# A change to a kernel

A Trainium2 kernel in raw Bass. Each change is traced through the code before it is run; then its result is given, and at the end why.

## The inputs

From the reference program:

~~~python
kernel_name = 'mk_audio_tower_d1_tok_audfeat512_r4_48f5ca'
~~~

The reference program's inputs, by name, type and shape:

~~~text
x: float32 [4, 32, 750]
L0_tok_W_ve: float32 [128, 32]
L0_tok_b_ve: float32 [128]
L0_tok_W_lin: float32 [128, 128]
L0_tok_b_lin: float32 [128]
L0_attn_basis: float32 [128, 128]
L0_attn_shared_q_w: float32 [128, 128]
L0_attn_shared_k_w: float32 [128, 128]
L0_attn_v_coeffs: float32 [128, 128]
L0_attn_o_coeffs: float32 [128, 128]
L0_attn_decay_logits: float32 [4]
L0_attn_out_scale: float32 []
L0_ffn_W1: float32 [128, 128]
L0_ffn_b1: float32 [128]
L0_ffn_W2: float32 [128, 128]
L0_ffn_b2: float32 [128]
~~~

## The kernel

This version passes the check below. Parts that the changes do not touch are left out, as marked.

~~~python
from contextlib import ExitStack
import concourse.bass as bass
from concourse import mybir
F32 = mybir.dt.float32
F32R = mybir.dt.float32r
ALU = mybir.AluOpType
ACT = mybir.ActivationFunctionType
B, CH, T = 4, 32, 750
D = 128
H, HD = 4, 32
C = 125
NC = T // C
W4 = B * C
STK = 3 * CH + 2
# ... lines 15 to 21 stand in the diff
          W1, b1, W2, b2, out):
    with ExitStack() as ctx:
        def sb(name, shape, dt=F32):
            return ctx.enter_context(nc.sbuf_tensor(name, shape, dt))
        def sem(name):
            return ctx.enter_context(nc.semaphore(name))
        IC = sb("ident_and_centring", [D, 2, D])
        ident, centre = IC[:, 0, :], IC[:, 1, :]
        block_mask = sb("block_mask", [D, H, HD])
        lo_rows = sb("lo_rows", [STK, 1])
# ... lines 32 to 36 left out
        wqk = sb("wqk", [D, 2 * D])
        w_basis = sb("w_basis", [D, D])
        w_vc = sb("w_vc", [D, D])
        w_oc = sb("w_oc", [D, D])
        w_1 = sb("w_1", [D, D])
        w_2 = sb("w_2", [D, D])
# ... lines 43 to 49 left out
        basis_ct = sb("basis_ct", [D, STK])
        tr4 = sb("tr4", [D, 4, D])
        w2_T = sb("w2_T", [D, D])
        o_T = sb("o_T", [D, D])
        w_hi = sb("w_hi", [STK, 4 * D], F32R)
        w_stk = sb("w_stk", [STK, 4 * D], F32R)
        Q0, K0, V0, H0 = 0, D, 2 * D, 3 * D
        gram = sb("gram", [D, 3, B, CH])
        gram_lin = sb("gram_lin", [D, 3])
# ... lines 59 to 74 stand in the diff
        keep = sb("keep", [D, T])
        last10 = sb("last10", [D, 1])
        s_lr = sb("s_lr", [D, T])
        s_rl = sb("s_rl", [D, T])
        z = sb("z", [D, T])
        z_hi = sb("z_hi", [D, T], F32R)
        z_lo = sb("z_lo", [D, T], F32R)
        z_stk = sb("z_stk", [STK, NC, B, C], F32R)
        quad = sb("quad", [D, 3, T])
# ... lines 84 to 94 left out
        k_dec = bufs("k_dec", [C, B, D])
# ... lines 96 to 98 left out
        q_dec = bufs("q_dec", [D, B, C])
# ... lines 100 to 102 left out
        state_m = bufs("state_m", [D, B, D])
        h2 = bufs("h2", [C, B, D])
        h2_b = bufs("h2_b", [C, B, D])
# ... lines 106 to 109 left out
        xn = bufs("xn", [C, B, D])
        xT = bufs("xT", [D, B, C])
        gT = bufs("gT", [D, B, C])
        y = bufs("y", [C, B, D])
        kv_ps = ctx.enter_context(nc.psum_tensor("kv_ps", [128, 1024], F32))
        hx_ps, qr_ps, kf_ps, f2_ps, s0_ps, s1_ps = (
            ctx.enter_context(nc.psum_tensor(n, [128, 512], F32))
            for n in ("hx_ps", "qr_ps", "kf_ps", "f2_ps", "s0_ps", "s1_ps"))
        st_ps, at_ps = kv_ps[:, 0:512], kv_ps[:, 512:1024]
        sc_ps = [s0_ps, s1_ps]
        gram3 = at_ps[:, 0:3 * STK].rearrange("p (a b) -> p a b", a=3)
        x_in, lin_in, ve_in, bl_in, qk_in, bas_in, vo_in, f_in, row_in, dec_in = (
            sem(n) for n in ("x_in", "lin_in", "ve_in", "bl_in", "qk_in", "bas_in", "vo_in", "f_in",
                             "row_in", "dec_in"))
        pool_c, pool_pw, dv_c = sem("pool_c"), sem("pool_pw"), sem("dv_c")
# ... lines 125 to 131 stand in the diff
        linT_ps, linT_ok, hrep_ps, projT_ps, projT_ok, qkrep_ps, qkT_ps, qkT_ok = (
            sem(n) for n in ("linT_ps", "linT_ok", "hrep_ps", "projT_ps", "projT_ok", "qkrep_ps",
                             "qkT_ps", "qkT_ok"))
        bct_ps, bct_ok, tr4_ps, tr4_ok, w2T_ps, w2T_ok, vo_ps, oT_ok = (
            sem(n) for n in ("bct_ps", "bct_ok", "tr4_ps", "tr4_ok", "w2T_ps", "w2T_ok", "vo_ps", "oT_ok"))
        rep_ok, kz_ok, whi_h, whi_qk, whi_v = (sem(n) for n in ("rep_ok", "kz_ok", "whi_h", "whi_qk", "whi_v"))
        whi_ok, wstk_ok = sem("whi_ok"), sem("wstk_ok")
        gram_ps, gramc_ps, gram_ok, gramc_ok = (
            sem(n) for n in ("gram_ps", "gramc_ps", "gram_ok", "gramc_ok"))
        z_ok, zhi_ok, zlo_ok, zstk_v, zstk_d, zstk_a, zone_ok = (
            sem(n) for n in ("z_ok", "zhi_ok", "zlo_ok", "zstk_v", "zstk_d", "zstk_a", "zone_ok"))
        quad_ps, quad_ok, ss_ps, ss_ok, pw_ok, scale_ok, stat_v = (
            sem(n) for n in ("quad_ps", "quad_ok", "ss_ps", "ss_ok", "pw_ok", "scale_ok", "stat_v"))
        (qkT_s, qT_ok, kT_ok, kv_s, kd_ok, vs_ok, h_s, h_ok, score_s, prob_ok, qd_ok, rT_s, rT_ok, st_s, st_ok,
         stm_ok, at_s, h2_ok, bn_ok, mv_ok, ve2_ok, rstd2_ok, xn_ok, xT_s, xT_ok, f1_s, gT_ok, h2b_ok, f2_s,
         y_ok) = (
            sem(n) for n in ("qkT_s", "qT_ok", "kT_ok", "kv_s", "kd_ok", "vs_ok", "h_s", "h_ok", "score_s",
                             "prob_ok", "qd_ok", "rT_s", "rT_ok", "st_s", "st_ok", "stm_ok", "at_s", "h2_ok",
                             "bn_ok", "mv_ok", "ve2_ok", "rstd2_ok", "xn_ok", "xT_s", "xT_ok", "f1_s", "gT_ok",
                             "h2b_ok", "f2_s", "y_ok"))
        out_ok = [sem(f"out_ok{n}") for n in range(NBUF)]
# ... lines 153 to 180 stand in the diff
            pool.memset(BL[:, :], 0.0).then_inc(bl0_ok, 1)
            pool.wait_ge(pool_c, 1)
            pool.affine_select(out=ident, in_=ident, compare_op=ALU.not_equal, fill=1.0, base=0,
                               pattern=[[-1, D]], channel_multiplier=1).then_inc(ident_ok, 1)
            pool.wait_ge(ident_ok, 1)
            pool.tensor_scalar(centre, ident, -1.0 / D, None, ALU.add).then_inc(centre_ok, 1)
            pool.dma_start(lg_row[:, :], logits.unsqueeze(0).broadcast_to([C, H])).then_inc(dec_in, 16)
            pool.dma_start(lg_col[:, :], logits.unsqueeze(1).unsqueeze(2).broadcast_to([H, HD, 1]))\
                .then_inc(dec_in, 16)
# ... lines 190 to 203 stand in the diff
            pool.wait_ge(f_in, 32)
            for w in (w_1, w_2):
                pool.affine_select(out=w[:, :], in_=w[:, :], compare_op=ALU.is_ge, fill=0.0, base=0,
                                   pattern=[[-1, D]], channel_multiplier=1).then_inc(tril_ok, 1)
            pool.wait_ge(tril_ok, 2)
            pool.memset(z_stk[3 * CH:STK, :, :, :].bitcast(F32), 1.0).then_inc(zone_ok, 1)
            pool.wait_ge(zone_ok, 1)
            pool.memset(kT[0][:, :, :, :], 0.0).then_inc(kz_ok, 1)
            pool.wait_ge(mask_ok, 1)
# ... lines 213 to 241 stand in the diff
                    if i >= NBUF:
                        pool.wait_ge(rT_s, i - NBUF + 2)
                    pool.tensor_tensor(state_m[n][:, :, :], state[n][:, :, :],
                                       block_mask[:, :, :].rearrange("p h d -> p (h d)").unsqueeze(1)
                                       .broadcast_to([D, B, D]), ALU.mult).then_inc(stm_ok, 1)
                pool.wait_ge(mv_ok, B * (i + 1))
                pool.tensor_scalar(ve2[n][:, :], mv[n][:, :, 1], EPS_LN, None, ALU.add).then_inc(ve2_ok, 1)
# ... lines 249 to 253 left out
                if i >= NBUF:
                    pool.wait_ge(y_ok, i - NBUF + 1)
                pool.tensor_tensor(h2_b[n][:, :, :], h2[n][:, :, :],
                                   b2_row[:, :].unsqueeze(1).broadcast_to([C, B, D]), ALU.add)\
                    .then_inc(h2b_ok, 1)
        @block.scalar
# ... lines 260 to 269 stand in the diff
            act.activation(proj_T[:, 0, :], hx_ps[:, 0:STK], ACT.Copy).then_inc(projT_ok, 1)
            act.wait_ge(hrep_ps, 1)
# ... lines 272 to 277 stand in the diff
            act.activation(tr4[:, :, :].rearrange("p a b -> p (a b)"), s0_ps[:, :], ACT.Copy)\
                .then_inc(tr4_ok, 1)
            act.wait_ge(vo_ps, 1)
            act.activation(w_hi[:, V0:H0], f2_ps[0:STK, 0:D], ACT.Copy).then_inc(whi_v, 1)
            act.wait_ge(zhi_ok, 1)
            for b in range(B):
                act.activation(z_stk[2 * CH:3 * CH, NC - 1, b, :],
                               z_hi[CH * b:CH * b + CH, (NC - 1) * C:T].bitcast(F32), ACT.Copy)\
# ... lines 286 to 288 left out
            act.activation(o_T[:, :], kv_ps[:, 0:D], ACT.Copy, scale=osc[:, 0:1]).then_inc(oT_ok, 1)
            act.wait_ge(w2T_ps, 1)
            act.activation(w2_T[:, :], s0_ps[:, 0:D], ACT.Copy).then_inc(w2T_ok, 1)
            def q_out(i):
                act.wait_ge(qkT_s, 2 * i + 1)
                if i >= NBUF:
                    act.wait_ge(qd_ok, i - NBUF)
                    act.wait_ge(score_s, H * (i - NBUF + 1))
                act.activation(qT[i % NBUF][:, :, :].rearrange("p b t -> p (b t)"), qr_ps[:, 0:W4], ACT.Copy)\
                    .then_inc(qT_ok, 1)
            def k_out(i):
                act.wait_ge(qkT_s, 2 * i + 2)
                if i < 2:
                    act.wait_ge(kz_ok, i + 1)
                else:
                    act.wait_ge(score_s, H * (i - 1))
                for h in range(H):
                    rows = slice(h * HD, (h + 1) * HD)
                    act.activation(kT[i % 2][rows, h, :, :].rearrange("p b t -> p (b t)"), kf_ps[rows, 0:W4],
                                   ACT.Copy).then_inc(kT_ok, 1)
            def h_out(i):
# ... lines 310 to 312 left out
                act.activation(h_tok[i % NBUF][:, :, :].rearrange("p b f -> p (b f)"), hx_ps[0:C, :], ACT.Copy)\
                    .then_inc(h_ok, 1)
            def r_out(i):
                act.wait_ge(rT_s, i + 1)
                if i >= NBUF:
# ... lines 318 to 369 stand in the diff
            dve.memset(lo_rows[:, :], 0.0).then_inc(lo_ok, 1)
# ... lines 371 to 376 stand in the diff
            dve.wait_ge(ve_in, 32)
            dve.tensor_scalar(VE[:, 0:3 * CH].rearrange("p (a c) -> p a c", a=3),
                              ve_raw[:, 0:CH].unsqueeze(1).broadcast_to([D, 3, CH]), 0.5 * ALPHA, None,
                              ALU.mult).then_inc(ve_ok, 1)
            dve.tensor_copy(VE[:, 3 * CH:STK], ve_raw[:, CH:CH + 1].broadcast_to([D, 2])).then_inc(ve_ok, 1)
            dve.wait_ge(x_in, 16)
            dve.tensor_tensor(xd[:, 1:T], xt[:, 1:T], xt[:, 0:T - 1], ALU.subtract).then_inc(dv_c, 1)
            dve.wait_ge(dv_c, 3)
            dve.tensor_scalar(last10[:, :], xd[:, T - 1:T], 1.0 / ALPHA, None, ALU.mult).then_inc(dv_c, 1)
            dve.tensor_tensor_scan(s_lr[:, :], keep[:, :], xd[:, :], 0.0, ALU.mult, ALU.add).then_inc(dv_c, 1)
            dve.wait_ge(dv_c, 4)
# ... lines 388 to 398 stand in the diff
                    dve.tensor_copy(z_stk[part * CH:(part + 1) * CH, NC - 1, b, :],
                                    src[CH * b:CH * b + CH, (NC - 1) * C:T].bitcast(F32)).then_inc(zstk_v, 1)
            def stack_w(ps, c0, c1, hi_ok):
                dve.wait_ge(hi_ok, 1)
                dve.scalar_tensor_tensor(out=w_stk[:, c0:c1], in0=w_hi[:, c0:c1].bitcast(F32),
                                         scalar=lo_rows[:, 0:1], in1=ps, op0=ALU.mult, op1=ALU.add)\
                    .then_inc(wstk_ok, 1)
# ... lines 406 to 414 stand in the diff
            dve.wait_ge(qkT_ok, 1)
            dve.wait_ge(projT_ok, 1)
# ... lines 417 to 428 stand in the diff
                dve.tensor_tensor(gram[:, a, :, :], gram3[:, a, 0:CH].unsqueeze(1).broadcast_to([D, B, CH]),
                                  block_mask[:, :, :], ALU.mult).then_inc(gram_ok, 1)
            dve.tensor_scalar(gram_lin[:, :], gram3[:, :, 3 * CH], 2.0, None, ALU.mult).then_inc(gram_ok, 1)
            dve.tensor_scalar(gram_c[:, 0:1], at_ps[0:C, 3 * STK:3 * STK + 1], 1.0 / D, EPS_LN, ALU.mult, ALU.add)\
                .then_inc(gram_ok, 1)
            dve.tensor_copy(gram_c[:, 1:3], at_ps[0:C, 3 * STK + 1:3 * STK + 3]).then_inc(gram_ok, 1)
            def quads(half):
                first = 3 * (1 - half)
                for a in range(3):
                    dve.wait_ge(quad_ps, first + a + 1)
                    dve.scalar_tensor_tensor(out=quad[:, a, half * HALF:(half + 1) * HALF],
                                             in0=quad_bank[half][a][:, 0:HALF], scalar=gram_lin[:, a:a + 1],
                                             in1=z[:, half * HALF:(half + 1) * HALF], op0=ALU.add,
                                             op1=ALU.mult).then_inc(quad_ok, 1)
            def sums(half):
                dve.wait_ge(ss_ps, 2 - half)
                for a in range(3):
                    at = (half * 3 + a) * HC * B
                    dve.tensor_scalar(ss[:, a, half, :], hx_ps[0:C, at:at + HC * B], gram_c[:, a:a + 1],
                                      EPS_LN if a == 0 else 0.0, ALU.add, ALU.max).then_inc(ss_ok, 1)
            def scales(half):
                k = 5 * (1 - half)
                dve.wait_ge(pw_ok, 2 - half)
                dve.reciprocal(rstd[:, half, :], nrm[:, 0, half, :]).then_inc(stat_v, 1)
                dve.wait_ge(stat_v, k + 1)
                rb = rstd[:, half, :].unsqueeze(1).broadcast_to([C, 2, HC * B])
                dve.tensor_tensor(nrm2[:, :, half, :], nrm[:, 1:3, half, :], rb, ALU.mult).then_inc(stat_v, 1)
# ... lines 456 to 459 left out
                dve.reciprocal(rec[:, :, half, :], nrm2[:, :, half, :]).then_inc(stat_v, 1)
                dve.wait_ge(stat_v, k + 4)
                dve.tensor_tensor(sc_qk[:, :, half, :], rec[:, :, half, :], rb, ALU.mult).then_inc(stat_v, 1)
# ... lines 463 to 465 left out
            kv = kv_ps[0:C, :].rearrange("p (b f) -> p b f", b=B)
            def probs(i, h):
                if h == 0 and i == 0:
                    dve.wait_ge(dmask_ok, 1)
                if h == 0 and i >= 2:
                    dve.wait_ge(rT_s, i - 1)
                dve.wait_ge(score_s, H * i + h + 1)
                dve.tensor_tensor(prob[i % 2][:, h, :, :],
                                  sc_ps[h % 2][0:C, 0:W4].rearrange("p (b t) -> p b t", b=B),
                                  dmask[:, h, :].unsqueeze(1).broadcast_to([C, B, C]), ALU.mult)\
                    .then_inc(prob_ok, 1)
            def keys(i):
# ... lines 478 to 490 stand in the diff
                dve.wait_ge(scale_ok, 1 if c >= HC else 2)
                if i >= NBUF:
                    dve.wait_ge(rT_s, i - NBUF + 1)
                dve.tensor_tensor(v_sc[n][:, :, :], kv[:, :, D:2 * D],
                                  sc_v[:, c // HC, (c % HC) * B:(c % HC) * B + B].unsqueeze(2)
                                  .broadcast_to([C, B, D]), ALU.mult).then_inc(vs_ok, 1)
            def carry_on(i):
                dve.wait_ge(st_s, i + 1)
                new = state[i % NBUF][:, :, :].rearrange("p b f -> p (b f)")
                if i >= NBUF:
                    dve.wait_ge(stm_ok, i - NBUF + 1)
                if i == 0:
# ... lines 503 to 520 stand in the diff
                dve.wait_ge(h_ok, i + 1)
                if i >= NBUF:
                    dve.wait_ge(h2b_ok, i - NBUF + 1)
                for b in range(B):
                    at = (c % HC) * B + b
                    dve.scalar_tensor_tensor(out=h2[n][:, b, :], in0=at_ps[0:C, b * D:(b + 1) * D],
                                             scalar=sc_qk[:, 0, c // HC, at:at + 1],
                                             in1=h_tok[n][:, b, :], op0=ALU.mult, op1=ALU.add)\
# ... lines 529 to 535 left out
            def normed(i):
                n = i % NBUF
                dve.wait_ge(rstd2_ok, i + 1)
                if i >= NBUF:
                    dve.wait_ge(xT_s, i - NBUF + 1)
# ... lines 541 to 549 stand in the diff
            scales(1)
            values(0)
            probs(0, 3)
            quads(0)
            carry_on(0)
            sums(0)
            residual(0)
            scales(0)
# ... lines 558 to 575 stand in the diff
            pe.wait_ge(centre_ok, 1)
            pe.matmul(kv_ps[:, 0:2 * D], w_lin[:, :], IC[:, :, :].rearrange("p a b -> p (a b)"),
                      start=True, stop=True).then_inc(linT_ps, 1)
# ... lines 579 to 581 left out
            pe.matmul(hx_ps[:, 0:STK], lin_T[:, D:2 * D], VE[:, :], start=True, stop=False)
            pe.matmul(hx_ps[:, 0:STK], centre, BL[:, :], start=False, stop=True).then_inc(projT_ps, 1)
            pe.matmul(s1_ps[0:STK, 0:D], VE[:, :], lin_T[:, 0:D], start=True, stop=False)
            pe.matmul(s1_ps[0:STK, 0:D], BL[:, :], ident, start=False, stop=True).then_inc(hrep_ps, 1)
            pe.wait_ge(projT_ok, 1)
            pe.wait_ge(qk_in, 32)
# ... lines 588 to 595 left out
            pe.wait_ge(vo_in, 32)
            pe.wait_ge(tril_ok, 2)
            for j, w in enumerate((w_vc, w_oc, w_basis, w_1)):
                ins = pe.transpose(s0_ps[:, j * D:(j + 1) * D], w[:, :], ident)
            ins.then_inc(tr4_ps, 1)
# ... lines 601 to 604 left out
            pe.matmul(kv_ps[:, 0:D], tr4[:, 1, :], tr4[:, 2, :], start=True, stop=True).then_inc(vo_ps, 1)
            pe.transpose(s0_ps[:, 0:D], w_2[:, :], ident).then_inc(w2T_ps, 1)
            def forms():
# ... lines 608 to 611 left out
                for a in range(3):
                    ins = pe.matmul(at_ps[0:C, 3 * STK + a:3 * STK + a + 1],
                                    proj_T[:, a, 3 * CH:3 * CH + 1].broadcast_to([D, C]),
                                    proj_T[:, a, 3 * CH:3 * CH + 1], start=True, stop=True)
                ins.then_inc(gram_ps, 1)
            def quads(half):
                if half == 1:
                    pe.wait_ge(gram_ok, 6)
                    pe.wait_ge(qT_ok, 1)
                    pe.wait_ge(kT_ok, H)
                    pe.wait_ge(wstk_ok, 3)
                else:
                    pe.wait_ge(prob_ok, 3)
                    pe.wait_ge(quad_ok, 3)
                for a in range(3):
                    pe.matmul(quad_bank[half][a][:, 0:HALF], gram[:, a, :, :].rearrange("p b c -> p (b c)"),
                              z[:, half * HALF:(half + 1) * HALF], start=True, stop=True).then_inc(quad_ps, 1)
            def sums(half):
                if half == 1:
# ... lines 631 to 634 left out
                for a in range(3):
                    pe.wait_ge(quad_ok, 3 * (1 - half) + a + 1)
                    for c in range(HC):
                        at = ((half * 3 + a) * HC + c) * B
                        first = half * HALF + c * C
# ... lines 640 to 656 stand in the diff
                    pe.wait_ge(oT_ok, 1)
                    pe.wait_ge(wstk_ok, 3)
                else:
                    pe.wait_ge(st_ok, i)
                for b in range(B):
# ... lines 662 to 665 left out
                    ins = pe.matmul(kv_ps[0:C, b * 2 * D:(b + 1) * 2 * D], z_stk[:, c, b, :],
                                    w_stk[:, K0:K0 + 2 * D], start=True, stop=True)
                    if b % 2:
                        ins.then_inc(kv_s, 1)
            def project_h(i):
# ... lines 671 to 673 left out
                if i > 1:
                    pe.wait_ge(xT_ok, i - 1)
                for b in range(B):
                    ins = pe.matmul(hx_ps[0:C, b * D:(b + 1) * D], z_stk[:, c, b, :],
                                    w_stk[:, H0:H0 + D], start=True, stop=True)
                ins.then_inc(h_s, 1)
            def score(i, h):
                if h == 0:
                    pe.wait_ge(qT_ok, i + 1)
                    if i == 0:
                        pe.wait_ge(w2T_ok, 1)
                pe.wait_ge(kT_ok, H * i + h + 1)
                if H * i + h >= 2:
                    pe.wait_ge(prob_ok, H * i + h - 1)
                for b in range(B):
# ... lines 689 to 702 stand in the diff
                        pe.wait_ge(prob_ok, H * (i + 1))
                    for h in range(H):
                        cols = slice(h * HD, (h + 1) * HD)
                        ins = pe.matmul(qr_ps[cols, b * C:(b + 1) * C], v_sc[n][:, b, cols],
                                        prob[i % 2][:, h, b, :], start=(i == 0 and b == 0),
                                        stop=(b == B - 1), skip_group_check=True)
                ins.then_inc(rT_s, 1)
            def carry(i):
                n = i % NBUF
                pe.wait_ge(kd_ok, i + 1)
                pe.wait_ge(vs_ok, i + 1)
                for b in range(B):
                    ins = pe.matmul(st_ps[:, b * D:(b + 1) * D], k_dec[n][:, b, :], v_sc[n][:, b, :],
                                    start=True, stop=True)
                ins.then_inc(st_s, 1)
            def attention_out(i):
                n = i % NBUF
                pe.wait_ge(rT_ok, i + 1)
                for b in range(B):
# ... lines 722 to 760 stand in the diff
            carry(0)
# ... lines 762 to 785 stand in the diff
def kernel(**inputs):
    import numpy as _np
    import concourse.bacc as _bacc
# ... lines 789 to 803 left out
~~~

## The check

Each version is built for the chip and then run in the instruction-level simulator with its race detector on. The run must end, and the outputs must be finite and agree with the reference within bounds. A version can fail by a data race, a semaphore race, a deadlock, NaN or inf, wrong values, a read of memory that it has not written, or a refusal by the build. The simulator fills memory that was never written with NaN and refuses most reads of bytes that still belong to an earlier tile.

## Change 1, to the kernel above

~~~diff
--- before.py
+++ after.py
@@ -15,7 +15,6 @@
 ALPHA = 0.1
 EPS_LN = 1e-5
 EPS_L2 = 1e-12
-LN_MAX = 2.0 ** 63
 NBUF = 3
 assert NC * C == T and B * CH == 128 and H * HD == D
 def build(nc, x, W_ve, b_ve, W_lin, b_lin, basis, wq, wk, v_coeffs, o_coeffs, logits, out_scale,
@@ -59,16 +58,14 @@
         gram_c = sb("gram_c", [C, 3])
         lg_row = sb("lg_row", [C, H])
         lg_col = sb("lg_col", [D, 1])
-        dec_row = sb("dec_row", [C, 4, H])
-        dec_col = sb("dec_col", [D, 4])
-        key_exp = sb("key_exp", [C, H])
-        t_part = sb("t_part", [C, 1])
-        t_left = sb("t_left", [D, C])
-        t_diff = sb("t_diff", [C, C])
-        t_full = sb("t_full", [D, 1])
-        key_pow = sb("key_pow", [C, H])
-        qry_pow = sb("qry_pow", [D, C])
-        chunk_pow = sb("chunk_pow", [D, 1])
+        dec_row = sb("dec_row", [C, 3, H])
+        dec_col = sb("dec_col", [D, 3])
+        before = sb("before", [C, C])
+        first_one = sb("first_one", [D, C + 1])
+        powers = sb("powers", [D, C + 1])
+        key_pow = sb("key_pow", [C, D])
+        qry_pow, chunk_pow = powers[:, C - 1::-1], powers[:, C:C + 1]
+        table_in = sb("table_in", [STK, 1])
         dmask = sb("dmask", [C, H, C])
         xt = sb("xt", [D, T])
         xd = sb("xd", [D, T])
@@ -125,7 +122,7 @@
         ident_ok, centre_ok, bl0_ok, lo_ok, mask_ok, tril_ok, ones_ok = (
             sem(n) for n in ("ident_ok", "centre_ok", "bl0_ok", "lo_ok", "mask_ok", "tril_ok", "ones_ok"))
         b1_in, osc_in, dec_u = sem("b1_in"), sem("osc_in"), sem("dec_u")
-        ln_ok, diff_ok, dmask_e, std_ok = sem("ln_ok"), sem("diff_ok"), sem("dmask_e"), sem("std_ok")
+        one_ok, before_ok, table_ok, keypow_ps = (sem(n) for n in ("one_ok", "before_ok", "table_ok", "keypow_ps"))
         exp_ok, dec_ok, pow_ok, dmask_ok, keypow_ok, half_ok = (
             sem(n) for n in ("exp_ok", "dec_ok", "pow_ok", "dmask_ok", "keypow_ok", "half_ok"))
         ve_ok = sem("ve_ok")
@@ -153,28 +150,38 @@
         HALF = T // 2
         HC = NC // 2
         quad_bank = {1: [qr_ps, kf_ps, f2_ps], 0: [kf_ps, f2_ps, s0_ps]}
+        def span(whole, other, part):
+            return (whole, 0, B) if part is None else ((whole, other)[part], part * B // 2, (part + 1) * B // 2)
         block = ctx.enter_context(nc.Block())
         @block.sync
         def _(sp):
+            sp.dma_start(xt[:, :], x.rearrange("b c t -> (b c) t")).then_inc(x_in, 16)
             sp.dma_start(ve_raw[:, 0:CH], W_ve).then_inc(ve_in, 16)
             sp.dma_start(ve_raw[:, CH:CH + 1], b_ve.unsqueeze(1)).then_inc(ve_in, 16)
             sp.dma_start(wqk[:, 0:D], wq).then_inc(qk_in, 16)
+            sp.dma_start(wqk[:, D:2 * D], wk).then_inc(qk_in, 16)
             sp.dma_start(w_basis[:, :], basis).then_inc(bas_in, 16)
             sp.dma_start(w_vc[:, :], v_coeffs).then_inc(vo_in, 16)
+            sp.dma_start(w_oc[:, :], o_coeffs).then_inc(vo_in, 16)
             sp.dma_start(w_1[:, :], W1).then_inc(f_in, 16)
+            sp.dma_start(w_2[:, :], W2).then_inc(f_in, 16)
             for part, src in enumerate((z_hi, z_lo, z_hi)):
-                sp.wait_ge((zhi_ok, zlo_ok, zhi_ok)[part], 1)
+                sp.wait_ge((zhi_ok, zlo_ok, zhi_ok)[part], 2)
                 for b in range(B):
                     sp.dma_start(z_stk[part * CH:(part + 1) * CH, 0:NC - 1, b, :].bitcast(F32),
                                  src[CH * b:CH * b + CH, 0:(NC - 1) * C].bitcast(F32)
                                  .rearrange("p (c t) -> p c t", t=C)).then_inc(zstk_d, 16)
-            for i in range(NC):
+            for i in range(NC - 1):
                 c = NC - 1 - i
                 sp.wait_ge(y_ok, i + 1)
                 sp.dma_start(out[:, c * C:(c + 1) * C, :].rearrange("b t f -> t b f"),
                              y[i % NBUF][:, :, :]).then_inc(out_ok[i % NBUF], 16)
+            for part, b0 in enumerate((0, B // 2)):
+                sp.wait_ge(y_ok, NC + part)
+                sp.dma_start(out[b0:b0 + B // 2, 0:C, :].rearrange("b t f -> t b f"),
+                             y[(NC - 1) % NBUF][:, b0:b0 + B // 2, :]).then_inc(out_ok[(NC - 1) % NBUF], 16)
             for n in range(NBUF):
-                sp.wait_ge(out_ok[n], 16 * (NC // NBUF))
+                sp.wait_ge(out_ok[n], 16 * (NC // NBUF + (n == (NC - 1) % NBUF)))
         @block.gpsimd
         def _(pool):
             pool.memset(ident, 0.0).then_inc(pool_c, 1)
@@ -190,14 +197,18 @@
             pool.dma_start(osc[:, :], out_scale.unsqueeze(0).broadcast_to([D, 1])).then_inc(osc_in, 16)
             pool.dma_start(b1_col[:, :], b1.unsqueeze(1)).then_inc(b1_in, 16)
             pool.dma_start(b2_row[:, :], b2.unsqueeze(0).broadcast_to([C, D])).then_inc(row_in, 16)
+            pool.memset(before[:, :], 0.0).then_inc(pool_c, 1)
+            pool.wait_ge(pool_c, 2)
+            pool.affine_select(out=before[:, :], in_=before[:, :], compare_op=ALU.not_equal, fill=1.0, base=-1,
+                               pattern=[[-1, C]], channel_multiplier=1).then_inc(before_ok, 1)
             pool.wait_ge(bl_in, 16)
             pool.wait_ge(bl0_ok, 1)
             pool.tensor_copy(BL[:, 3 * CH:STK], b_lin_col[:, 0:1].broadcast_to([D, 2])).then_inc(bl0_ok, 1)
             pool.memset(block_mask[:, :, :], 1.0).then_inc(pool_c, 1)
-            pool.wait_ge(pool_c, 2)
+            pool.wait_ge(pool_c, 3)
             pool.affine_select(out=block_mask[:, :, :], in_=block_mask[:, :, :], compare_op=ALU.is_ge, fill=0.0,
                                base=0, pattern=[[-HD, H], [0, HD]], channel_multiplier=1).then_inc(pool_c, 1)
-            pool.wait_ge(pool_c, 3)
+            pool.wait_ge(pool_c, 4)
             pool.affine_select(out=block_mask[:, :, :], in_=block_mask[:, :, :], compare_op=ALU.is_ge, fill=0.0,
                                base=HD - 1, pattern=[[HD, H], [0, HD]], channel_multiplier=-1)\
                 .then_inc(mask_ok, 1)
@@ -213,29 +224,17 @@
             pool.tensor_copy(ones_blk[:, 1, :], block_mask[:, :, 0]).then_inc(ones_ok, 1)
             pool.tensor_scalar(ones_blk[:, 0, :], block_mask[:, :, 0], 1.0 / D, None, ALU.mult)\
                 .then_inc(ones_ok, 1)
-            pool.iota(t_diff[:, :], pattern=[[-1, C]], base=-1, channel_multiplier=1,
-                      allow_small_or_imprecise_dtypes=True).then_inc(pool_pw, 1)
-            pool.iota(t_part[:, :], pattern=[[0, 1]], base=0, channel_multiplier=1,
-                      allow_small_or_imprecise_dtypes=True).then_inc(pool_pw, 1)
-            pool.iota(t_left[:, :], pattern=[[-1, C]], base=C - 1, channel_multiplier=0,
-                      allow_small_or_imprecise_dtypes=True).then_inc(pool_pw, 1)
-            pool.memset(t_full[:, :], float(C)).then_inc(pool_pw, 1)
             pool.memset(minus_half[:, :], -0.5).then_inc(half_ok, 1)
-            pool.wait_ge(pool_pw, 4)
-            pool.tensor_scalar(t_diff[:, :], t_diff[:, :], 0.0, None, ALU.max).then_inc(diff_ok, 1)
             pool.memset(kT[1][:, :, :, :], 0.0).then_inc(kz_ok, 1)
-            pool.wait_ge(dmask_e, 1)
-            pool.affine_select(out=dmask[:, :, :], in_=dmask[:, :, :], compare_op=ALU.is_ge, fill=0.0, base=-1,
-                               pattern=[[0, H], [-1, C]], channel_multiplier=1).then_inc(dmask_ok, 1)
             for i in range(NC):
                 n = i % NBUF
                 if i > 0:
                     pool.wait_ge(qT_ok, i + 1)
-                    pool.wait_ge(pow_ok, 2)
+                    pool.wait_ge(pow_ok, 1)
                     if i > NBUF:
                         pool.wait_ge(rT_s, i - NBUF + 1)
                     pool.tensor_tensor(q_dec[n][:, :, :], qT[n][:, :, :],
-                                       qry_pow[:, :].unsqueeze(1).broadcast_to([D, B, C]),
+                                       qry_pow.unsqueeze(1).broadcast_to([D, B, C]),
                                        ALU.mult).then_inc(qd_ok, 1)
                 if i < NC - 1:
                     pool.wait_ge(st_ok, i + 1)
@@ -260,10 +259,8 @@
         def _(act):
             act.dma_start(w_lin[:, :], W_lin).then_inc(lin_in, 16)
             act.dma_start(b_lin_col[:, 0:1], b_lin.unsqueeze(1)).then_inc(bl_in, 16)
-            act.dma_start(xt[:, :], x.rearrange("b c t -> (b c) t")).then_inc(x_in, 16)
-            act.dma_start(wqk[:, D:2 * D], wk).then_inc(qk_in, 16)
-            act.dma_start(w_oc[:, :], o_coeffs).then_inc(vo_in, 16)
-            act.dma_start(w_2[:, :], W2).then_inc(f_in, 16)
+            act.wait_ge(lo_ok, 1)
+            act.activation(table_in[:, :], lo_rows[:, :], ACT.Exp).then_inc(table_ok, 1)
             act.wait_ge(linT_ps, 1)
             act.activation(lin_T[:, :], kv_ps[:, 0:2 * D], ACT.Copy).then_inc(linT_ok, 1)
             act.wait_ge(projT_ps, 1)
@@ -272,6 +269,9 @@
             act.activation(w_hi[:, H0:H0 + D], s1_ps[0:STK, 0:D], ACT.Copy).then_inc(whi_h, 1)
             act.wait_ge(qkrep_ps, 1)
             act.activation(w_hi[:, Q0:V0], qr_ps[0:STK, 0:2 * D], ACT.Copy).then_inc(whi_qk, 1)
+            act.wait_ge(dec_in, 32)
+            act.activation(dec_row[:, 0, :], lg_row[:, :], ACT.Exp, scale=-1.0).then_inc(exp_ok, 1)
+            act.activation(dec_col[:, 0:1], lg_col[:, :], ACT.Exp, scale=-1.0).then_inc(exp_ok, 1)
             act.wait_ge(bct_ps, 1)
             act.activation(basis_ct[:, :], f2_ps[:, 0:STK], ACT.Copy).then_inc(bct_ok, 1)
             act.wait_ge(tr4_ps, 1)
@@ -318,52 +318,44 @@
                     act.wait_ge(at_s, i - NBUF + 1)
                 act.activation(rT[i % NBUF][:, :, :].rearrange("p b t -> p (b t)"), qr_ps[:, 0:W4], ACT.Copy)\
                     .then_inc(rT_ok, 1)
-            def ffn_in(i):
-                act.wait_ge(xT_s, i + 1)
+            def ffn_in(i, part=None):
+                n, (ps, b0, b1) = i % NBUF, span(hx_ps, sc_ps[0], part)
+                act.wait_ge(xT_s, i + 1 + (part or 0))
                 if i >= NBUF:
                     act.wait_ge(f1_s, i - NBUF + 1)
-                act.activation(xT[i % NBUF][:, :, :].rearrange("p b t -> p (b t)"), hx_ps[:, 0:W4], ACT.Copy)\
+                act.activation(xT[n][:, b0:b1, :].rearrange("p b t -> p (b t)"), ps[:, b0 * C:b1 * C], ACT.Copy)\
                     .then_inc(xT_ok, 1)
-            def ffn_gelu(i):
-                act.wait_ge(f1_s, i + 1)
+            def ffn_gelu(i, part=None):
+                n, (ps, b0, b1) = i % NBUF, span(kf_ps, sc_ps[1], part)
+                act.wait_ge(f1_s, i + 1 + (part or 0))
                 if i == 0:
                     act.wait_ge(b1_in, 16)
                 if i >= NBUF:
                     act.wait_ge(f2_s, i - NBUF + 1)
-                act.activation(gT[i % NBUF][:, :, :].rearrange("p b t -> p (b t)"), kf_ps[:, 0:W4], ACT.Gelu,
+                act.activation(gT[n][:, b0:b1, :].rearrange("p b t -> p (b t)"), ps[:, b0 * C:b1 * C], ACT.Gelu,
                                bias=b1_col[:, 0:1]).then_inc(gT_ok, 1)
             def roots(half):
                 act.wait_ge(ss_ok, 3 * (2 - half))
                 act.activation(nrm[:, :, half, :], ss[:, :, half, :], ACT.Sqrt).then_inc(pw_ok, 1)
-            act.wait_ge(dec_in, 32)
-            act.activation(dec_row[:, 0, :], lg_row[:, :], ACT.Exp, scale=-1.0).then_inc(exp_ok, 1)
-            act.activation(dec_col[:, 0:1], lg_col[:, :], ACT.Exp, scale=-1.0).then_inc(exp_ok, 1)
             q_out(0)
             k_out(0)
-            act.wait_ge(dec_u, 2)
-            act.activation(dec_row[:, 2, :], dec_row[:, 1, :], ACT.Ln).then_inc(ln_ok, 1)
-            act.activation(dec_col[:, 2:3], dec_col[:, 1:2], ACT.Ln).then_inc(ln_ok, 1)
             h_out(0)
-            act.wait_ge(dec_ok, 3)
-            act.wait_ge(diff_ok, 1)
-            for h in range(H):
-                ins = act.activation(dmask[:, h, :], t_diff[:, :], ACT.Exp, scale=dec_row[:, 3, h:h + 1])
-            ins.then_inc(dmask_e, 1)
-            act.activation(key_pow[:, :], key_exp[:, :], ACT.Exp).then_inc(keypow_ok, 1)
-            act.activation(qry_pow[:, :], t_left[:, :], ACT.Exp, scale=dec_col[:, 3:4]).then_inc(pow_ok, 1)
-            act.activation(chunk_pow[:, :], t_full[:, :], ACT.Exp, scale=dec_col[:, 3:4]).then_inc(pow_ok, 1)
             roots(1)
             r_out(0)
             roots(0)
+            q_out(1)
+            k_out(1)
             for i in range(1, NC):
-                q_out(i)
-                k_out(i)
                 h_out(i)
                 ffn_in(i - 1)
+                ffn_gelu(i - 1)
                 r_out(i)
-                ffn_gelu(i - 1)
-            ffn_in(NC - 1)
-            ffn_gelu(NC - 1)
+                if i < NC - 1:
+                    q_out(i + 1)
+                    k_out(i + 1)
+            for half in range(2):
+                ffn_in(NC - 1, half)
+                ffn_gelu(NC - 1, half)
         @block.vector
         def _(dve):
             dve.memset(xd[:, 0:1], 0.0).then_inc(dv_c, 1)
@@ -371,6 +363,8 @@
             dve.wait_ge(lo_ok, 1)
             dve.memset(lo_rows[2 * CH:3 * CH, :], -1.0).then_inc(lo_ok, 1)
             dve.memset(keep[:, :], 1.0 - ALPHA).then_inc(dv_c, 1)
+            dve.memset(first_one[:, 1:C + 1], 0.0).then_inc(one_ok, 1)
+            dve.memset(first_one[:, 0:1], 1.0).then_inc(one_ok, 1)
             dve.wait_ge(ident_ok, 1)
             dve.tensor_scalar(lo_rows[3 * CH:STK, :], ident[3 * CH:STK, STK - 1:STK], -1.0, None, ALU.mult)\
                 .then_inc(lo_ok, 1)
@@ -388,11 +382,14 @@
             dve.tensor_tensor_scan(s_rl[:, ::-1], keep[:, :], xd[:, ::-1], last10[:, 0:1], ALU.mult,
                                    ALU.add).then_inc(dv_c, 1)
             dve.wait_ge(dv_c, 6)
-            dve.tensor_tensor(z[:, :], s_lr[:, :], s_rl[:, :], ALU.add).then_inc(z_ok, 1)
-            dve.wait_ge(z_ok, 1)
-            dve.tensor_copy(z_hi[:, :], z[:, :]).then_inc(zhi_ok, 1)
-            dve.wait_ge(zhi_ok, 1)
-            dve.tensor_tensor(z_lo[:, :], z[:, :], z_hi[:, :].bitcast(F32), ALU.subtract).then_inc(zlo_ok, 1)
+            def split_z(t0, t1, k):
+                dve.tensor_tensor(z[:, t0:t1], s_lr[:, t0:t1], s_rl[:, t0:t1], ALU.add).then_inc(z_ok, 1)
+                dve.wait_ge(z_ok, k)
+                dve.tensor_copy(z_hi[:, t0:t1], z[:, t0:t1]).then_inc(zhi_ok, 1)
+                dve.wait_ge(zhi_ok, k)
+                dve.tensor_tensor(z_lo[:, t0:t1], z[:, t0:t1], z_hi[:, t0:t1].bitcast(F32), ALU.subtract)\
+                    .then_inc(zlo_ok, 1)
+            split_z(T - C, T, 1)
             for part, src in ((0, z_hi), (1, z_lo)):
                 dve.wait_ge((zhi_ok, zlo_ok)[part], 1)
                 for b in range(B):
@@ -406,9 +403,7 @@
             dve.wait_ge(lo_ok, 3)
             stack_w(qr_ps[0:STK, 0:2 * D], Q0, V0, whi_qk)
             stack_w(s1_ps[0:STK, 0:D], H0, H0 + D, whi_h)
-            dve.wait_ge(exp_ok, 2)
-            dve.tensor_scalar(dec_row[:, 1, :], dec_row[:, 0, :], 1.0, LN_MAX, ALU.add, ALU.min).then_inc(dec_u, 1)
-            dve.tensor_scalar(dec_col[:, 1:2], dec_col[:, 0:1], 1.0, LN_MAX, ALU.add, ALU.min).then_inc(dec_u, 1)
+            split_z(0, T - C, 2)
             dve.wait_ge(qkT_ps, 1)
             dve.tensor_copy(proj_T[:, 1:3, :].rearrange("p a b -> p (a b)"), kf_ps[:, 0:2 * STK])\
                 .then_inc(qkT_ok, 1)
@@ -417,12 +412,21 @@
             dve.tensor_copy(proj_rep[:, :, :, :], proj_T[:, :, 0:CH].unsqueeze(2).broadcast_to([D, 3, B, CH]))\
                 .then_inc(rep_ok, 1)
             stack_w(f2_ps[0:STK, 0:D], V0, H0, whi_v)
-            dve.wait_ge(ln_ok, 2)
-            dve.tensor_scalar(dec_row[:, 3, :], dec_row[:, 2, :], -1.0, None, ALU.mult).then_inc(dec_ok, 1)
-            dve.tensor_scalar(dec_col[:, 3:4], dec_col[:, 2:3], -1.0, None, ALU.mult).then_inc(dec_ok, 1)
-            dve.wait_ge(pool_pw, 4)
-            dve.tensor_scalar(key_exp[:, :], dec_row[:, 2, :], t_part[:, 0:1], -1.0, ALU.mult, ALU.mult)\
-                .then_inc(dec_ok, 1)
+            dve.wait_ge(exp_ok, 2)
+            dve.tensor_scalar(dec_row[:, 1, :], dec_row[:, 0, :], 1.0, None, ALU.add).then_inc(dec_u, 1)
+            dve.tensor_scalar(dec_col[:, 1:2], dec_col[:, 0:1], 1.0, None, ALU.add).then_inc(dec_u, 1)
+            dve.wait_ge(dec_u, 2)
+            dve.reciprocal(dec_row[:, 2, :], dec_row[:, 1, :]).then_inc(dec_ok, 1)
+            dve.reciprocal(dec_col[:, 2:3], dec_col[:, 1:2]).then_inc(dec_ok, 1)
+            dve.wait_ge(dec_ok, 2)
+            dve.wait_ge(before_ok, 1)
+            dve.wait_ge(one_ok, 2)
+            for h in range(H):
+                ins = dve.tensor_tensor_scan(dmask[:, h, ::-1], dec_row[:, 2, h:h + 1].broadcast_to([C, C]),
+                                             before[:, ::-1], 0.0, ALU.mult, ALU.add)
+            ins.then_inc(dmask_ok, 1)
+            dve.tensor_tensor_scan(powers[:, :], dec_col[:, 2:3].broadcast_to([D, C + 1]), first_one[:, :],
+                                   0.0, ALU.mult, ALU.add).then_inc(pow_ok, 1)
             dve.wait_ge(gram_ps, 1)
             dve.wait_ge(mask_ok, 1)
             for a in range(3):
@@ -478,13 +482,13 @@
                 n = i % NBUF
                 dve.wait_ge(kv_s, 2 * i + 2)
                 if i == 0:
+                    dve.wait_ge(keypow_ps, 1)
+                    dve.tensor_copy(key_pow[:, :], f2_ps[0:C, 0:D]).then_inc(keypow_ok, 1)
                     dve.wait_ge(keypow_ok, 1)
                 if i >= NBUF:
                     dve.wait_ge(st_s, i - NBUF + 1)
-                dve.tensor_tensor(k_dec[n][:, :, :].rearrange("p b (h d) -> p b h d", h=H),
-                                  kv[:, :, 0:D].rearrange("p b (h d) -> p b h d", h=H),
-                                  key_pow[:, :].unsqueeze(1).unsqueeze(3).broadcast_to([C, B, H, HD]),
-                                  ALU.mult).then_inc(kd_ok, 1)
+                dve.tensor_tensor(k_dec[n][:, :, :], kv[:, :, 0:D],
+                                  key_pow[:, :].unsqueeze(1).broadcast_to([C, B, D]), ALU.mult).then_inc(kd_ok, 1)
             def values(i):
                 n, c = i % NBUF, NC - 1 - i
                 dve.wait_ge(kv_s, 2 * i + 2)
@@ -503,18 +507,18 @@
                     dve.tensor_copy(new, st_ps).then_inc(st_ok, 1)
                 else:
                     dve.wait_ge(st_ok, i)
-                    dve.wait_ge(pow_ok, 2)
+                    dve.wait_ge(pow_ok, 1)
                     dve.scalar_tensor_tensor(
                         out=new, in0=state[(i - 1) % NBUF][:, :, :].rearrange("p b f -> p (b f)"),
-                        scalar=chunk_pow[:, 0:1], in1=st_ps, op0=ALU.mult, op1=ALU.add).then_inc(st_ok, 1)
-            def last_sum(i):
-                n = i % NBUF
-                dve.wait_ge(f2_s, i + 1)
+                        scalar=chunk_pow, in1=st_ps, op0=ALU.mult, op1=ALU.add).then_inc(st_ok, 1)
+            def last_sum(i, part=None):
+                n, (ps, b0, b1) = i % NBUF, span(f2_ps, qr_ps, part)
+                dve.wait_ge(f2_s, i + 1 + (part or 0))
                 dve.wait_ge(h2b_ok, i + 1)
                 if i >= NBUF:
                     dve.wait_ge(out_ok[n], 16 * (i // NBUF))
-                dve.tensor_tensor(y[n][:, :, :], f2_ps[0:C, :].rearrange("p (b f) -> p b f", b=B),
-                                  h2_b[n][:, :, :], ALU.add).then_inc(y_ok, 1)
+                dve.tensor_tensor(y[n][:, b0:b1, :], ps[0:C, b0 * D:b1 * D].rearrange("p (b f) -> p b f", f=D),
+                                  h2_b[n][:, b0:b1, :], ALU.add).then_inc(y_ok, 1)
             def residual(i):
                 n, c = i % NBUF, NC - 1 - i
                 dve.wait_ge(at_s, i + 1)
@@ -541,9 +545,9 @@
                 for b in range(B):
                     dve.tensor_scalar(xn[n][:, b, :], h2[n][:, b, :], mv[n][:, b, 0:1], rstd2[n][:, b:b + 1],
                                       ALU.subtract, ALU.mult).then_inc(xn_ok, 1)
-            quads(1)
             probs(0, 0)
             probs(0, 1)
+            quads(1)
             keys(0)
             sums(1)
             probs(0, 2)
@@ -558,18 +562,19 @@
             for i in range(1, NC):
                 probs(i, 0)
                 probs(i, 1)
+                normed(i - 1)
                 if i < NC - 1:
                     keys(i)
                 values(i)
                 probs(i, 2)
-                normed(i - 1)
                 probs(i, 3)
                 if i < NC - 1:
                     carry_on(i)
                 last_sum(i - 1)
                 residual(i)
             normed(NC - 1)
-            last_sum(NC - 1)
+            for part in range(2):
+                last_sum(NC - 1, part)
         @block.tensor
         def _(pe):
             pe.wait_ge(lin_in, 16)
@@ -640,17 +645,20 @@
                         ins = pe.matmul(hx_ps[0:C, at:at + B], quad[:, a, first:first + C],
                                         ones_blk[:, min(a, 1), :], start=True, stop=True)
                 ins.then_inc(ss_ps, 1)
-            def project_qk(i):
-                c = NC - 1 - i
-                zc = z_stk[:, c, :, :].rearrange("p b t -> p (b t)")
+            def project_q(i):
                 if i > 0:
                     pe.wait_ge(rT_ok, i)
-                pe.matmul(qr_ps[:, 0:W4], w_stk[:, Q0:Q0 + D], zc, start=True, stop=True).then_inc(qkT_s, 1)
+                pe.matmul(qr_ps[:, 0:W4], w_stk[:, Q0:Q0 + D],
+                          z_stk[:, NC - 1 - i, :, :].rearrange("p b t -> p (b t)"),
+                          start=True, stop=True).then_inc(qkT_s, 1)
+            def project_k(i):
                 if i == 0:
                     pe.wait_ge(qkT_ok, 1)
                 if i > 1:
                     pe.wait_ge(gT_ok, i - 1)
-                pe.matmul(kf_ps[:, 0:W4], w_stk[:, K0:K0 + D], zc, start=True, stop=True).then_inc(qkT_s, 1)
+                pe.matmul(kf_ps[:, 0:W4], w_stk[:, K0:K0 + D],
+                          z_stk[:, NC - 1 - i, :, :].rearrange("p b t -> p (b t)"),
+                          start=True, stop=True).then_inc(qkT_s, 1)
             def project_kv(i):
                 c = NC - 1 - i
                 if i == 0:
@@ -689,14 +697,14 @@
                     ins = pe.matmul(sc_ps[h % 2][0:C, b * C:(b + 1) * C], kT[i % 2][:, h, b, :],
                                     qT[i % NBUF][:, b, :], start=True, stop=True)
                 ins.then_inc(score_s, 1)
+            def recall(i):
+                pe.wait_ge(qd_ok, i)
+                pe.wait_ge(stm_ok, i)
+                for b in range(B):
+                    pe.matmul(qr_ps[:, b * C:(b + 1) * C], state_m[(i - 1) % NBUF][:, b, :],
+                              q_dec[i % NBUF][:, b, :], start=(b == 0), stop=False, skip_group_check=True)
             def retrieve(i):
                 n = i % NBUF
-                if i > 0:
-                    pe.wait_ge(qd_ok, i)
-                    pe.wait_ge(stm_ok, i)
-                    for b in range(B):
-                        pe.matmul(qr_ps[:, b * C:(b + 1) * C], state_m[(i - 1) % NBUF][:, b, :],
-                                  q_dec[n][:, b, :], start=(b == 0), stop=False, skip_group_check=True)
                 pe.wait_ge(vs_ok, i + 1)
                 for b in range(B):
                     if b == 0:
@@ -722,39 +730,44 @@
                     ins = pe.matmul(at_ps[0:C, b * D:(b + 1) * D], rT[n][:, b, :], o_T[:, :],
                                     start=True, stop=True)
                 ins.then_inc(at_s, 1)
-            def ffn_turn(i):
-                n = i % NBUF
+            def ffn_turn(i, part=None):
+                n, (ps, b0, b1) = i % NBUF, span(hx_ps, sc_ps[0], part)
                 pe.wait_ge(h_ok, min(i + 2, NC))
-                for b in range(B):
+                for b in range(b0, b1):
                     pe.wait_ge(xn_ok, B * i + b + 1)
-                    ins = pe.transpose(hx_ps[:, b * C:(b + 1) * C], xn[n][:, b, :], ident[0:C, 0:C])
+                    ins = pe.transpose(ps[:, b * C:(b + 1) * C], xn[n][:, b, :], ident[0:C, 0:C])
                 ins.then_inc(xT_s, 1)
-            def ffn_1(i):
-                pe.wait_ge(xT_ok, i + 1)
-                pe.matmul(kf_ps[:, 0:W4], tr4[:, 3, :], xT[i % NBUF][:, :, :].rearrange("p b t -> p (b t)"),
+            def ffn_1(i, part=None):
+                n, (ps, b0, b1) = i % NBUF, span(kf_ps, sc_ps[1], part)
+                pe.wait_ge(xT_ok, i + 1 + (part or 0))
+                pe.matmul(ps[:, b0 * C:b1 * C], tr4[:, 3, :], xT[n][:, b0:b1, :].rearrange("p b t -> p (b t)"),
                           start=True, stop=True).then_inc(f1_s, 1)
-            def ffn_2(i):
-                n = i % NBUF
-                pe.wait_ge(gT_ok, i + 1)
+            def ffn_2(i, part=None):
+                n, (ps, b0, b1) = i % NBUF, span(f2_ps, qr_ps, part)
+                pe.wait_ge(gT_ok, i + 1 + (part or 0))
                 if i > 0:
                     pe.wait_ge(y_ok, i)
-                for b in range(B):
-                    ins = pe.matmul(f2_ps[0:C, b * D:(b + 1) * D], gT[n][:, b, :], w2_T[:, :],
+                for b in range(b0, b1):
+                    ins = pe.matmul(ps[0:C, b * D:(b + 1) * D], gT[n][:, b, :], w2_T[:, :],
                                     start=True, stop=True)
                 ins.then_inc(f2_s, 1)
             pe.wait_ge(wstk_ok, 2)
             pe.wait_ge(zone_ok, 1)
             pe.wait_ge(zstk_v, 2 * B)
             pe.wait_ge(zstk_a, B)
-            project_qk(0)
+            project_q(0)
+            project_k(0)
             project_h(0)
             forms()
-            quads(1)
             score(0, 0)
             score(0, 1)
+            pe.wait_ge(pow_ok, 1)
+            pe.wait_ge(wstk_ok, 3)
+            pe.transpose(f2_ps[0:C, 0:D], powers[:, 0:C], ident).then_inc(keypow_ps, 1)
             project_kv(0)
+            quads(1)
+            score(0, 2)
             sums(1)
-            score(0, 2)
             score(0, 3)
             retrieve(0)
             quads(0)
@@ -762,24 +775,32 @@
             attention_out(0)
             sums(0)
             pe.wait_ge(zstk_d, 16 * 3 * B)
+            project_q(1)
+            project_k(1)
             for i in range(1, NC):
-                project_qk(i)
                 project_h(i)
                 score(i, 0)
                 score(i, 1)
+                score(i, 2)
                 project_kv(i)
-                score(i, 2)
                 score(i, 3)
                 ffn_turn(i - 1)
+                recall(i)
                 ffn_1(i - 1)
                 retrieve(i)
                 if i < NC - 1:
                     carry(i)
+                    project_q(i + 1)
                 ffn_2(i - 1)
+                if i < NC - 1:
+                    project_k(i + 1)
                 attention_out(i)
-            ffn_turn(NC - 1)
-            ffn_1(NC - 1)
-            ffn_2(NC - 1)
+            for part in range(2):
+                ffn_turn(NC - 1, part)
+            for part in range(2):
+                ffn_1(NC - 1, part)
+            for part in range(2):
+                ffn_2(NC - 1, part)
 _INS = ['x', 'L0_tok_W_ve', 'L0_tok_b_ve', 'L0_tok_W_lin', 'L0_tok_b_lin', 'L0_attn_basis',
         'L0_attn_shared_q_w', 'L0_attn_shared_k_w', 'L0_attn_v_coeffs', 'L0_attn_o_coeffs',
         'L0_attn_decay_logits', 'L0_attn_out_scale', 'L0_ffn_W1', 'L0_ffn_b1', 'L0_ffn_W2', 'L0_ffn_b2']
~~~

### Trace

1. Hunks in order.
   - Constants: `LN_MAX` goes.
   - Buffers: `dec_row`/`dec_col` drop to 3 columns. `before`, `first_one`, `powers`, `key_pow` [C, D] and `table_in` are new. `qry_pow` and `chunk_pow` become views of `powers`.
   - Semaphores: `one_ok`, `before_ok`, `table_ok`, `keypow_ps` are new.
   - sync: weight loads move here, z waits become 2, and the last output is stored in two halves.
   - gpsimd: `before` is built, `pool_c` waits shift by one, the iotas go.
   - scalar: an early Exp reads `lo_rows` into `table_in`; the decay Exps move up; q/k evacuations move; the last FFN runs in halves.
   - vector: z is split, decay tables come from scans, `key_pow` is copied out of `f2_ps`, and `quads(1)` moves behind `probs(0, 1)`.
   - tensor: `project_qk` is split, `recall` is separated, `powers` is transposed into `f2_ps`, `project_kv(0)` precedes `quads(1)`, and the tail runs in halves.

2. Is the decay arithmetic right? `dec_col[:, 2:3]` is 1/(1+exp(-l)) = r. The scan over 126 columns gives 1, r, r², …, r^125. `powers[:, C - 1::-1]` is r^124 … r^0, the old `t_left` exponents, and `powers[:, C:C + 1]` is r^125. `before` has a one where p - 1 - t = 0. The reversed scan gives r^(p-1-t) for t < p and zero elsewhere, matching the old masked Exp. The transpose of columns 0..124 is [125, 128], entry r^t for the head of column d. The values agree with the old tables.

3. Are the scan inputs written first? `before_ok` 1 comes from the affine_select, after its memset is held by `pool_c` 2. `one_ok` 2 covers both memsets of `first_one`. `dec_ok` 2 covers the reciprocals, and `exp_ok` 2 precedes `dec_u`. The gpsimd counts are ident 1, `before` 2, block_mask memset 3, first select 4; the waits read 2, 3, 4 accordingly.

4. Does the split z hold? `split_z(T - C, T, 1)` writes columns 625..749, which the vector and scalar copies of chunk 5 read after counts of 1. `split_z(0, T - C, 2)` raises all three counts to 2, and sync waits for 2 before it reads columns 0..624. `quads(1)` on tensor reads z 375..749 after `gram_ok` 6. The vector queue raises that after its own wait on `z_ok` 2, so z is closed there.

5. The early Exp: `act.wait_ge(lo_ok, 1)` then `act.activation(table_in[:, :], lo_rows[:, :], ACT.Exp)`. It reads all 98 partitions of `lo_rows`. Who else writes them? Vector does `dve.memset(lo_rows[:, :], 0.0).then_inc(lo_ok, 1)`, then `dve.wait_ge(lo_ok, 1)` and `dve.memset(lo_rows[2 * CH:3 * CH, :], -1.0)`. Rows 64..95 are thus rewritten on exactly the event that releases the scalar read.

6. Could another wait order that pair? `table_ok` is raised by the Exp, but no printed line on vector waits for it; the stretch between the two memsets is printed in full. The later write, `lo_rows[3 * CH:STK, :]`, waits for `ident_ok`, raised by gpsimd without reference to scalar. Before its wait, scalar only issues two DMAs. The Trainium skill's architecture page says that engines run in parallel and synchronize only through semaphores. So the read of rows 64..95 and the write of -1 have no order in either direction. `table_in` being a throwaway does not remove the overlapping access. This is a data race, and it arises near the kernel's start.

7. `f2_ps` and `key_pow`. Tensor issues `pe.transpose(f2_ps[0:C, 0:D], powers[:, 0:C], ident)` after `wstk_ok` 3, so the old V operand has been read. Then come `project_kv(0)` and `quads(1)`. `quad_bank[1]` is `[qr_ps, kf_ps, f2_ps]`, so a = 2 writes `f2_ps[:, 0:375]`, covering the transposed table. Does `quads(1)` wait for the copy? Its waits are `gram_ok` 6, `qT_ok` 1, `kT_ok` 4, `wstk_ok` 3; none is `keypow_ok`.

8. When does vector copy it? The order is `probs(0, 0)`, `probs(0, 1)`, `quads(1)`, `keys(0)`, and the copy is in `keys(0)`. Vector's own `quads(1)` waits for `quad_ps` 3, i.e. until the f2 product has landed. The copy therefore always reads Gram products in place of r^t. It is ordered through `quad_ps`, so it is not a race; it is a finite, wrong `key_pow` that enters `k_dec` and every later state. On every schedule this gives a second fault, visible only at the output comparison.

9. `project_kv(0)` writes `kv_ps[0:C, 0:1024]`, whose upper bank is `at_ps`, holding `gram3`. Earlier, `quads(1)` and its `gram_ok` 6 stood in front of it. Now the printed waits are `oT_ok`, `wstk_ok` 3 and `pow_ok` 1, all reachable before vector reads `gram3`. The first lines of its per-batch loop are left out and may hold a wait, so this stays open.

10. Does anything stop earlier by deadlock? Tensor's `pow_ok` wait needs the scans, which need the Exps on scalar, `before` on gpsimd and `whi_v`; none needs scores. `quads(1)` on vector needs `score(0, 1)`, issued earlier on tensor. `score(0, 2)` needs `prob_ok` 1, raised before vector's `quads(1)`. In the loop, `project_q(i + 1)` needs `rT_ok` i+1, from `r_out(i)` after `retrieve(i)`. `project_k(i + 1)` needs `gT_ok` i, from `ffn_gelu(i - 1)`, which scalar runs before `r_out(i)`. No cycle shows.

11. The tail: `ffn_turn(5, 1)` writes `s0_ps` columns 250..499 after `xn_ok` 23, which vector raises after `probs(5, 3)`. `ffn_1(5, 1)` uses `s1_ps` under the same order, and `ffn_2(5, 1)` uses `qr_ps` after `rT_ok` 6, awaited in `attention_out(5)`. `y_ok` ends at 7; sync waits for 6 and 7, and slot 2 expects 16 * 3. The counts fit.

12. Weighing: the `lo_rows` conflict is unordered in the printed code and occurs within the first instructions, so the race detector should meet it before any output exists. The overwritten `key_pow` is certain too, but shows only at the final comparison. The forecast is a data race on `lo_rows`, with wrong values as the failure should the detector miss it.

Verdict before the run: it fails with a data race (chance of passing: 2 in 100).

### Result

The version failed with a data race.

~~~text
RaceCondition: Single-core race (core 0)
READ(lo_rows) without proper synchronization with prior op WRITE(lo_rows) which is DVE instruction #3, but this READ is only synchronized with DVE instructions through #2.
Prior Instruction I-371 : DVE Memset wait:S[lo_ok]>=1 out=[dt.float32@lo_rows_set+64:[[1, 32], [1, 1]]] mode=Const constant=3212836864  update:S[lo_ok]++1
Current Instruction I-213 : ACT Activation wait:S[lo_ok]>=1 out=[dt.float32@table_in_set:[[1, 98], [1, 1]]] in=[dt.float32@lo_rows_set:[[1, 98], [1, 1]], 0, 1, 0] func=ActivationFunctionType.Exp  update:S[table_ok]++1
~~~

## Trying a fix

Steps 5 and 6 found it: ACT's `Exp`, I-213, reads 98 partitions of `lo_rows` after `lo_ok` 1, unordered with DVE instruction #3, I-371, writing from partition 64. Of `lo_ok`'s counts, only 3 covers every write. Steps 7 to 9 name two further `f2_ps` and `at_ps` places, mended too.

~~~diff
--- before.py
+++ after.py
@@ -260,5 +260,5 @@
             act.dma_start(w_lin[:, :], W_lin).then_inc(lin_in, 16)
             act.dma_start(b_lin_col[:, 0:1], b_lin.unsqueeze(1)).then_inc(bl_in, 16)
-            act.wait_ge(lo_ok, 1)
+            act.wait_ge(lo_ok, 3)
             act.activation(table_in[:, :], lo_rows[:, :], ACT.Exp).then_inc(table_ok, 1)
             act.wait_ge(linT_ps, 1)
@@ -483,6 +483,4 @@
                 dve.wait_ge(kv_s, 2 * i + 2)
                 if i == 0:
-                    dve.wait_ge(keypow_ps, 1)
-                    dve.tensor_copy(key_pow[:, :], f2_ps[0:C, 0:D]).then_inc(keypow_ok, 1)
                     dve.wait_ge(keypow_ok, 1)
                 if i >= NBUF:
@@ -548,4 +546,6 @@
             probs(0, 0)
             probs(0, 1)
+            dve.wait_ge(keypow_ps, 1)
+            dve.tensor_copy(key_pow[:, :], f2_ps[0:C, 0:D]).then_inc(keypow_ok, 1)
             quads(1)
             keys(0)
@@ -622,4 +622,5 @@
             def quads(half):
                 if half == 1:
+                    pe.wait_ge(keypow_ok, 1)
                     pe.wait_ge(gram_ok, 6)
                     pe.wait_ge(qT_ok, 1)
@@ -765,4 +766,5 @@
             pe.wait_ge(wstk_ok, 3)
             pe.transpose(f2_ps[0:C, 0:D], powers[:, 0:C], ident).then_inc(keypow_ps, 1)
+            pe.wait_ge(gram_ok, 6)
             project_kv(0)
             quads(1)
~~~

`lo_ok` 3 puts the early Exp behind all three writes. The `key_pow` copy now precedes `quads(1)` on both engines, and `gram_ok` 6 guards `at_ps` before `project_kv(0)`. No cycle shows: the copy needs only `score(0, 1)` and the transpose, both issued earlier, and the Gram reads need no scores. The remaining risk is a slot or bank conflict in the reordered loop, part of which rests on left-out lines; a pass is more likely. Chance of passing: 80 in 100.

The patched version passed the check.

The pass shows that no race or wrong value remains in the simulator; the patched version was not run on a chip. `lo_ok` 3 cures the race and gives up the Exp's start before `ident_ok`. No run tested the `key_pow` hunks alone. The try calls `at_ps` a further place, but step 9 says "this stays open": `gram_ok` 6 there rests on left-out lines and may add order that already stood.

## Why change 1 failed

The deciding rule is on the Trainium skill's architecture page: separate engines are ordered only by semaphores. Before the change no printed scalar line read `lo_rows`; vector's `stack_w` reads it after `lo_ok` 3.

The overlap exists on a chip too, but no printed line reads `table_in`, so this race alone should change no result (not run).

The second fault was real in the code but was never run to a comparison. Bytes of a PSUM bank that are still needed may be overwritten only after their last read, which here is the copy into `key_pow`. Before the change `key_pow` came from scalar's Exp and never lay in `f2_ps`.

The trace in hindsight. The forecast was right; steps 5 and 6 decided it.

One list is incomplete. Step 9 says "Now the printed waits are `oT_ok`, `wstk_ok` 3 and `pow_ok` 1"; `score(0, 0)` and `score(0, 1)` ahead of it also wait for `qT_ok` 1, `w2T_ok` 1 and `kT_ok` 2. None of these waits for vector's reads of `gram3`, so the doubt stood, resting on left-out lines.

The patched version puts `gram_ok` 6 in front of `project_kv(0)`, so its pass does not tell whether a left-out line already gave that order. The pass does bear out steps 2, 4, 10 and 11.

To carry over. When a new instruction on another engine reads a buffer filled by several writes, check that it is ordered after every overlapping write that it should follow and before any later one, even if its result is thrown away. When data is placed in a PSUM bank that a later product writes, check that the product waits for the last read of the overlapping bytes that are still needed.
